# A change to a kernel

A Trainium2 kernel in raw Bass. Each change is traced through the code before it is run; then its result is given, and at the end why.

## The inputs

From the reference program:

~~~python
kernel_name = 'mk_vit_tower_cls_d1_tok_img768_r4_23d01a'
~~~

The reference program's inputs, by name, type and shape:

~~~text
x: float32 [64, 3, 112, 112]
cls_tok: float32 [1, 1, 192]
L0_tok_W: float32 [3840, 192]
L0_tok_b: float32 [192]
L0_tok_gamma: float32 [192]
L0_tok_beta: float32 [192]
L0_attn_Wq: float32 [192, 96]
L0_attn_Wk: float32 [192, 96]
L0_attn_Wv: float32 [192, 192]
L0_attn_Wgk1: float32 [192, 16]
L0_attn_Wgk2: float32 [16, 96]
L0_attn_bgk2: float32 [96]
L0_attn_Wg: float32 [192, 192]
L0_attn_o_norm_w: float32 [16]
L0_attn_Wo: float32 [192, 192]
L0_ffn_f_know: float32 [128, 192, 128]
L0_ffn_r_know: float32 [128, 128, 192]
L0_ffn_W_fk: float32 [192, 64]
L0_ffn_b_fk: float32 [64]
L0_ffn_W_rk: float32 [192, 64]
L0_ffn_b_rk: float32 [64]
L0_ffn_emb_fk: float32 [128, 64]
L0_ffn_emb_rk: float32 [128, 64]
~~~

## The kernel

This version passes the check below. Parts that the changes do not touch are left out, as marked.

~~~python
from contextlib import ExitStack
import numpy as np
import concourse.bass as bass
from concourse import mybir
from concourse.alu_op_type import AluOpType as ALU
ACT = mybir.ActivationFunctionType
F32, BF16 = mybir.dt.float32, mybir.dt.bfloat16
I32, U32, U16 = mybir.dt.int32, mybir.dt.uint32, mybir.dt.uint16
AX = mybir.AxisListType
B, C, HW, PATCH = 64, 3, 112, 16
GRID = HW // PATCH
NPATCH = GRID * GRID
T = NPATCH + 1
D, KD, H = 192, 96, 12
HK, HV = KD // H, D // H
LR = 16
DH = D // 2
PAIRS = B // 2
ROWS = 2 * T
PROWS = 2 * NPATCH
WIN = PATCH + 2
HALF = WIN // 2
KC = C * WIN
XW = HW + 2
EPS = 1e-5
GATE_DIV = 16.0
CLAMP = 43.0 * GATE_DIV
NTOK = B * T
NTILE = NTOK // 128
NN, R, DS, TOPK = 128, 128, 64, 4
GQ = 4
MAXT = (NTOK * TOPK + NN * 127) // 128
NG = -(-MAXT // GQ)
NG += NG % 2
SLOTS = NG * GQ * 128
SH = ((1, 1), (2, 2), (2, 0), (0, 2), (0, 0))
def vit_kernel(nc, x, cls_tok, tok_W, tok_b, tok_gamma, tok_beta, Wq, Wk, Wv, Wgk1, Wgk2, bgk2, Wg,
               o_norm_w, Wo, f_know, r_know, W_fk, b_fk, W_rk, b_rk, emb_fk, emb_rk, out):
    h1_d = nc.dram_tensor("h1_d", [NTOK, D], F32, kind="Internal").ap()
    xs_d = nc.dram_tensor("xs_d", [SLOTS, D], F32, kind="Internal").ap()
    hp_d = nc.dram_tensor("hp_d", [SLOTS, R], F32, kind="Internal").ap()
    hs_d = nc.dram_tensor("hs_d", [SLOTS, R], F32, kind="Internal").ap()
    op_d = nc.dram_tensor("op_d", [SLOTS, D], F32, kind="Internal").ap()
    out_d = out.rearrange("b t d -> (b t) d")
    with ExitStack() as top:
        def sbt(name, shape, dt=F32):
            return top.enter_context(nc.sbuf_tensor(name, shape, dt))
# ... lines 48 to 50 left out
        psum = [top.enter_context(nc.psum_tensor(f"bank{i}", [128, 512], F32)) for i in range(8)]
        sems = {}
        def S(name):
            if name not in sems:
                sems[name] = top.enter_context(nc.semaphore(name))
            return sems[name]
        def hold(eng, name, value, who):
            eng.wait_ge(S(name), value)
            eng.sem_inc(S(f"passed_{who}"), 1)
        K = dict(nc=nc, S=S, hold=hold, know=know, ident=ident, mhalf=mhalf, psum=psum, h1_d=h1_d, xs_d=xs_d,
# ... lines 61 to 64 left out
NCHUNK = (PAIRS - 2) // 2
KCH = 6
NMASK = 9
TAIL = NCHUNK * KCH
def part1(K, x, cls_tok, tok_W, tok_b, tok_gamma, tok_beta, Wq, Wk, Wv, Wgk1, Wgk2, bgk2, Wg, o_norm_w, Wo,
# ... lines 70 to 72 left out
    with ExitStack() as ctx:
        def sb(name, shape, dt=F32):
            return ctx.enter_context(nc.sbuf_tensor(name, shape, dt))
        S, hold = K["S"], K["hold"]
# ... lines 77 to 80 left out
        weff = sb("weff", [2 * KC, HALF, D])
        raw = sb("raw", [KC, 2, GRID, XW])
        img = sb("img", [2 * KC, 2, 2, GRID, HW])
        wq = sb("wq", [DH, 2, KD]); wk = sb("wk", [DH, 2, KD])
        wgk = sb("wgk", [DH, 2, KD]); wgk1T = sb("wgk1T", [LR, 2, DH])
        wgk1 = sb("wgk1", [DH, 2, LR]); wgk2 = sb("wgk2", [LR, KD])
        wv = sb("wv", [DH, 2, D]); wg = sb("wg", [DH, 2, D]); wo = sb("wo", [DH, 2, D])
        onw = sb("onw", [DH, 1]); bgk = sb("bgk", [KD, 1])
        tokb = sb("tokb", [128, D]); gam = sb("gam", [128, D]); bet = sb("bet", [128, D])
        causal = sb("causal", [128, T])
        headm = sb("headm", [KD, H])
        carry = sb("carry", [KD, 2, T])
        s0 = sb("s0", [128, D]); st6 = sb("st6", [128, 2, 6]); mv = sb("mv", [128, 2, 2])
        rs0 = sb("rs0", [128, 1]); rs1 = sb("rs1", [128, 1]); ve = sb("ve", [128, 2])
        xn0 = sb("xn0", [128, D]); xg = sb("xg", [128, D]); xn = sb("xn", [ROWS, D])
        hnT = sb("hnT", [DH, 2, 128])
        zz = sb("zz", [KD, ROWS]); mz = sb("mz", [KD, ROWS]); az = sb("az", [KD, ROWS]); ez = sb("ez", [KD, ROWS])
        lz = sb("lz", [KD, ROWS]); gl = sb("gl", [KD, 2, T]); gs = sb("gs", [KD, 2, T])
        dd = sb("dd", [KD, 2, T]); dc = sb("dc", [KD, 2, T]); eq = sb("eq", [KD, ROWS]); ek = sb("ek", [KD, ROWS])
        qt = sb("qt", [KD, 2, T]); kt = sb("kt", [KD, 2, 2, 64]); qx = sb("qx", [KD, 2, 2, H, T])
        vv = sb("vv", [128, 2, H, 2, HV]); att = sb("att", [128, 2, H, T])
        sq = sb("sq", [T, H * 2 * HV]); ms = sb("ms", [T, H * 2]); mse = sb("mse", [T, H * 2]); rso = sb("rso", [T, H * 2])
        on = sb("on", [T, 2, D]); eg = sb("eg", [DH, 2 * ROWS]); eg1 = sb("eg1", [DH, 2 * ROWS])
        sg = sb("sg", [DH, 2 * ROWS]); gate = sb("gate", [DH, 2, 2, ROWS]); oT = sb("oT", [DH, 2, 2, ROWS])
        ps_tok, ps_T, ps_qkg, ps_vg, ps_sa, ps_sb, ps_o, ps_wo = psum
        block = ctx.enter_context(nc.Block())
        N, DEPTH = PAIRS, 3
        T0 = 6
        def ticks(eng, body):
            for t in range(T0):
                body(t, t % 2, lambda d, t=t: 0 <= t - d < N, t)
            with eng.Fori(0, (N - T0) // 2) as j:
                for u in range(2):
                    body(T0 + u + 2 * j, u, lambda d: True, T0)
            for t in range(N, N + DEPTH):
                body(t, t % 2, lambda d, t=t: 0 <= t - d < N, t)
        @block.sync
        def _(eng):
# ... lines 119 to 132 left out
            def load_pair(i, u, first):
                if not first or i:
                    hold(eng, "img", i * 32, "sp")
                for b in range(2):
                    src = xr[:, :, bass.ds(i * 2 + b, 1), :, :]
                    for c in range(C):
                        p = c * WIN
                        eng.dma_start(raw[p + 1:p + 17, b, :, 1:1 + HW], src[c, :, 0]).then_inc(S("rows"), 16)
                    eng.dma_start(raw[0:KC:WIN, b, 1:GRID, 1:1 + HW],
                                  src[:, PATCH - 1, 0, 0:GRID - 1, :]).then_inc(S("rows"), 16)
                    eng.dma_start(raw[WIN - 1:KC:WIN, b, 0:GRID - 1, 1:1 + HW],
                                  src[:, 0, 0, 1:GRID, :]).then_inc(S("rows"), 16)
                hold(eng, "rows", i * 160 + 160, "sp")
                if not first:
# ... lines 147 to 154 left out
            eng.wait_ge(S("weff_done"), 1)
            eng.wait_ge(S("cst"), 9)
            pads = []
            for dst in (xs_d, hs_d):
# ... lines 159 to 161 left out
            def clear(flat, at, n, m):
                eng.dma_start(flat[:, bass.ds(at, n * m)].rearrange("p (n m) -> p n m", n=n),
                              zeros[:, 0:m].unsqueeze(1).to_broadcast([128, n, m])).then_inc(S("zeroed"), 16)
            with eng.Fori(0, NCHUNK) as j:
                for u in range(2):
# ... lines 167 to 178 left out
            for b in range(2):
                eng.dma_start(h1v[b, 1:T], h_res[b * NPATCH:(b + 1) * NPATCH, :, :]).then_inc(S("h1_out"), 16)
                eng.dma_start(h1v[b, 0:1], h_res[PROWS + b:PROWS + b + 1, :, :]).then_inc(S("h1_out"), 16)
            eng.wait_ge(S("h1_out"), 64)
            eng.wait_ge(S("know_in"), 32 * NCHUNK)
            eng.wait_ge(S("zeroed"), 32 * NCHUNK + 32)
        @block.gpsimd
        def _(eng):
            eng.memset(know[:, 0:5 * HALF * D], 0.0).then_inc(S("cleared"), 1)
            eng.memset(raw[:, :, :, :], 0.0).then_inc(S("img_clear"), 1)
            eng.memset(img[:, :, :, :, :], 0.0).then_inc(S("img_clear"), 1)
            eng.memset(zeros[:, :], 0.0).then_inc(S("cst"), 1)
            eng.memset(mhalf[:, :], -0.5).then_inc(S("cst"), 1)
            eng.memset(ident[:, :], 0.0).then_inc(S("cst"), 1)
            eng.memset(causal[:, :], 0.0).then_inc(S("cst"), 1)
            eng.memset(headm[:, :], 1.0).then_inc(S("cst"), 1)
            eng.memset(carry[:, :, :], 1.0).then_inc(S("cst"), 1)
            eng.memset(kt[:, :, :, :], 0.0).then_inc(S("cst"), 1)
            eng.memset(vv[:, :, :, :, :], 0.0).then_inc(S("cst"), 1)
            eng.memset(hnT[:, :, :], 0.0).then_inc(S("cst"), 1)
            eng.wait_ge(S("cst"), 9)
            done = 0
            def masked(tile, keep, fill, base, step, channel):
                nonlocal done
                if done:
                    eng.wait_ge(S("masks"), done)
                eng.affine_select(out=tile, in_=tile, compare_op=keep, fill=fill, base=base,
                                  pattern=[[step, tile.shape[1]]], channel_multiplier=channel).then_inc(S("masks"), 1)
                done += 1
# ... lines 208 to 215 left out
            eng.memset(carry[:, :, 0:1], 0.0).then_inc(S("masks"), 1)
            eng.memset(carry[:, :, NPATCH:T], 0.0).then_inc(S("masks"), 1)
            eng.wait_ge(S("masks"), NMASK)
            def power(dst, src, n, name):
                eng.tensor_tensor(dst, src, mhalf[0:src.shape[0], 0:n], ALU.pow).then_inc(S(name), 1)
            def tick(t, u, has, first):
                if has(3):
# ... lines 223 to 229 left out
                if has(1):
                    i = t - 1
                    eng.wait_ge(S("qt"), i + 1)
                    if first >= 3:
                        eng.wait_ge(S("scores"), i - 1)
                    for b in range(2):
                        eng.tensor_tensor(qx[:, 1 - u, b, :, :], qt[:, b, :].unsqueeze(1).to_broadcast([KD, H, T]),
                                          headm[:, :].unsqueeze(2).to_broadcast([KD, H, T]),
                                          ALU.mult).then_inc(S("qx"), 1)
            ticks(eng, tick)
        @block.scalar
        def _(eng):
            rowv = lambda v: v.rearrange("(o n) -> o n", o=1)
            for dst, src in ((tokb, tok_b), (gam, tok_gamma), (bet, tok_beta)):
                eng.dma_start(dst[:, :], rowv(src).to_broadcast([128, D])).then_inc(S("ld"), 16)
            eng.dma_start(h_res[PROWS:ROWS, :, :],
                          cls_tok.rearrange("a b d -> a (b d)").unsqueeze(1).to_broadcast([2, PAIRS, D])).then_inc(S("ld"), 16)
            for dst, src in ((wq, Wq), (wk, Wk), (wv, Wv), (wg, Wg), (wo, Wo), (wgk1, Wgk1)):
                eng.dma_start(dst[:, :, :], src.rearrange("(k p) n -> p k n", p=DH)).then_inc(S("ld"), 16)
            eng.dma_start(wgk2[:, :], Wgk2).then_inc(S("ld"), 16)
            eng.dma_start(bgk[:, :], bgk2.rearrange("(p o) -> p o", o=1)).then_inc(S("ld"), 16)
            for h in range(KD // HV):
                eng.dma_start(onw[h * HV:(h + 1) * HV, :], o_norm_w.rearrange("(p o) -> p o", o=1)).then_inc(S("ld"), 16)
            def tick(t, u, has, first):
                if has(1):
                    i = t - 1
                    eng.wait_ge(S("T1"), i + 1)
                    if first >= 2:
                        eng.wait_ge(S("proj"), i)
                    src = ps_T[0:DH, 0:2 * ROWS].rearrange("p (k c) -> p k c", k=2)
                    dst = hnT[:, :, 0:ROWS].rearrange("p k (b t) -> p k b t", b=2)
                    eng.activation(dst[:, :, :, 0:NPATCH], src[:, :, 0:PROWS].rearrange("p k (b t) -> p k b t", b=2),
                                   ACT.Copy).then_inc(S("hnT"), 1)
                    eng.activation(dst[:, :, :, NPATCH], src[:, :, PROWS:ROWS], ACT.Copy).then_inc(S("hnT"), 1)
                if has(3):
                    i = t - 3
                    eng.wait_ge(S("pv"), i + 1)
                    if first >= 4:
                        eng.wait_ge(S("ms"), i)
                    eng.activation(sq[:, :], ps_o[0:T, 0:2 * D], ACT.Square).then_inc(S("sq"), 1)
                if has(1):
                    i = t - 1
                    gk = ps_qkg[0:KD, 2 * ROWS:3 * ROWS]
# ... lines 273 to 285 left out
                    if first >= 2:
                        eng.wait_ge(S("eg1"), i)
                    eng.activation(eg[:, :], ps_vg[0:DH, D:D + 2 * ROWS], ACT.Exp, scale=-1.0).then_inc(S("eg"), 1)
                    if first >= 3:
                        eng.wait_ge(S("pv"), i - 1)
                    for b in range(2):
                        eng.activation(vv[64 * b:64 * b + 64, 1 - u, :, b, :],
                                       ps_vg[64 * b:64 * b + 64, 0:D].rearrange("p (h v) -> p h v", h=H),
                                       ACT.Copy).then_inc(S("vv"), 1)
                    eng.wait_ge(S("dc"), i + 1)
                    if first >= 2:
                        eng.wait_ge(S("qt"), i)
                        eng.wait_ge(S("kt"), i)
                    flat = dc[:, :, :].rearrange("p b t -> p (b t)")
                    eng.activation(ek[:, :], flat, ACT.Exp, scale=-1.0 / GATE_DIV).then_inc(S("ek"), 1)
# ... lines 301 to 303 left out
        def _(eng):
            eng.wait_ge(S("w_in"), 480)
            for n in range(4):
                a = stage[0:2 * KC, 0] if n == 0 else weff[:, :, :]
                if n:
                    eng.wait_ge(S("wsum"), n)
                eng.tensor_tensor(weff[:, :, :], a, stage[0:2 * KC, n + 1], ALU.add).then_inc(S("wsum"), 1)
            eng.wait_ge(S("wsum"), 4)
            eng.wait_ge(S("ld"), 16 * 18)
            eng.wait_ge(S("masks"), NMASK)
            eng.tensor_scalar(wo[:, :, :], wo[:, :, :], onw[:, 0:1], None, ALU.mult).then_inc(S("weff_done"), 1)
            eng.wait_ge(S("w1T"), 1)
            eng.tensor_copy(wgk1T[:, :, :], ps_T[0:LR, 0:D].rearrange("p (k c) -> p k c", k=2)).then_inc(S("w1Tc"), 1)
            eng.wait_ge(S("wgkps"), 1)
            eng.tensor_copy(wgk[:, :, :], ps_T[0:DH, 0:2 * KD].rearrange("p (k c) -> p k c", k=2)).then_inc(S("wgk"), 1)
            def norm_stats(src, rows, l, i):
                eng.bn_stats(st6[0:rows, l, :], src).then_inc(S(f"st{l}"), 1)
                hold(eng, f"st{l}", i + 1, "dve")
                eng.bn_aggr(mv[0:rows, l, :], st6[0:rows, l, :]).then_inc(S(f"mv{l}"), 1)
                eng.wait_ge(S(f"mv{l}"), i + 1)
                eng.tensor_scalar(ve[0:rows, l:l + 1], mv[0:rows, l, 1:2], EPS, None, ALU.add).then_inc(S(f"ve{l}"), 1)
            def tick(t, u, has, first):
                if has(3):
                    i = t - 3
                    eng.wait_ge(S("sq"), i + 1)
                    eng.tensor_reduce(ms[:, :], sq[:, :].rearrange("p (g v) -> p g v", v=HV), AX.X,
                                      ALU.add).then_inc(S("ms"), 1)
                    eng.wait_ge(S("ms"), i + 1)
                    eng.tensor_scalar(mse[:, :], ms[:, :], 1.0 / HV, EPS, ALU.mult, ALU.add).then_inc(S("mse"), 1)
                if has(2):
                    i = t - 2
                    if first >= 4:
                        eng.wait_ge(S("pv"), i - 1)
                    eng.wait_ge(S("scores"), i + 1)
                    for n, bank in enumerate((ps_sa, ps_sb)):
                        eng.tensor_tensor(att[:, u, 6 * n:6 * n + 6, :],
                                          bank[:, 0:300].rearrange("p (h t) -> p h t", h=6),
                                          causal[:, :].unsqueeze(1).to_broadcast([128, 6, T]),
                                          ALU.mult).then_inc(S("att"), 1)
                if has(3):
                    i = t - 3
                    eng.wait_ge(S("rso"), i + 1)
                    if first >= 4:
                        eng.wait_ge(S("T2"), i)
                    eng.tensor_tensor(on[:, :, :].rearrange("p b (h v) -> p h b v", h=H),
                                      ps_o[0:T, 0:2 * D].rearrange("p (h b v) -> p h b v", h=H, b=2),
                                      rso[:, :].rearrange("p (h b) -> p h b", h=H).unsqueeze(3).to_broadcast([T, H, 2, HV]),
                                      ALU.mult).then_inc(S("on"), 1)
                if has(0):
                    i = t
                    eng.wait_ge(S("tok"), i + 1)
                    eng.tensor_tensor(s0[0:PROWS, :], ps_tok[0:PROWS, 0:D], tokb[0:PROWS, :], ALU.add).then_inc(S("s0"), 1)
                    hold(eng, "s0", i + 1, "dve")
                    norm_stats(s0[0:PROWS, :], PROWS, 0, i)
                if has(3):
                    i = t - 3
                    eng.wait_ge(S("T2"), i + 1)
                    if first >= 5:
                        eng.wait_ge(S("wo"), i - 1)
                    src = ps_T[0:DH, 256:256 + 2 * ROWS].rearrange("p (k b t) -> p k b t", k=2, b=2)
                    gv = gate[:, 1 - u, :, :].rearrange("p k (b t) -> p k b t", b=2)
                    dst = oT[:, 1 - u, :, :]
                    eng.tensor_tensor(dst[:, :, 0:PROWS].rearrange("p k (b t) -> p k b t", b=2), src[:, :, :, 0:NPATCH],
                                      gv[:, :, :, 0:NPATCH], ALU.mult).then_inc(S("oT"), 1)
                    eng.tensor_tensor(dst[:, :, PROWS:ROWS], src[:, :, :, NPATCH], gv[:, :, :, NPATCH],
                                      ALU.mult).then_inc(S("oT"), 1)
                if has(0):
                    i = t
                    eng.wait_ge(S("rs0"), i + 1)
                    eng.tensor_scalar(xn0[0:PROWS, :], s0[0:PROWS, :], mv[0:PROWS, 0, 0:1], rs0[0:PROWS, 0:1],
                                      ALU.subtract, ALU.mult).then_inc(S("xn0"), 1)
                    eng.wait_ge(S("xn0"), i + 1)
                    eng.tensor_tensor(xg[0:PROWS, :], xn0[0:PROWS, :], gam[0:PROWS, :], ALU.mult).then_inc(S("xg"), 1)
                    eng.wait_ge(S("xg"), i + 1)
                    eng.tensor_tensor(h_res[0:PROWS, i, :], xg[0:PROWS, :], bet[0:PROWS, :], ALU.add).then_inc(S("h0"), 1)
                    hold(eng, "h0", i + 1, "dve")
                    norm_stats(h_res[0:ROWS, i, :], ROWS, 1, i)
                if has(1):
                    i = t - 1
                    eng.wait_ge(S("zz"), i + 1)
                    eng.tensor_scalar(mz[:, :], zz[:, :], 0.0, None, ALU.min).then_inc(S("mz"), 1)
                    eng.wait_ge(S("mz"), i + 1)
                    eng.wait_ge(S("lz"), i + 1)
                    eng.tensor_tensor(gl[:, :, :].rearrange("p b t -> p (b t)"), mz[:, :], lz[:, :],
                                      ALU.subtract).then_inc(S("gl"), 1)
                    eng.wait_ge(S("gl"), i + 1)
                    eng.tensor_tensor(gl[:, :, 0:1], gl[:, :, 0:1], gl[:, :, NPATCH:T], ALU.add).then_inc(S("gl2"), 1)
                    eng.wait_ge(S("gl2"), i + 1)
                    eng.tensor_tensor_scan(gs[:, :, :].rearrange("p b t -> p (b t)"),
                                           carry[:, :, :].rearrange("p b t -> p (b t)"),
                                           gl[:, :, :].rearrange("p b t -> p (b t)"), 0.0, ALU.mult,
                                           ALU.add).then_inc(S("gs"), 1)
                    eng.wait_ge(S("gs"), i + 1)
                    eng.tensor_tensor(dd[:, :, :], gs[:, :, :], gs[:, :, T // 2 - 1:T // 2].to_broadcast([KD, 2, T]),
                                      ALU.subtract).then_inc(S("dd"), 1)
                    eng.wait_ge(S("dd"), i + 1)
                    if first >= 2:
                        eng.wait_ge(S("eq"), i)
                    eng.tensor_scalar(dc[:, :, :], dd[:, :, :], -CLAMP, CLAMP, ALU.max, ALU.min).then_inc(S("dc"), 1)
                    eng.wait_ge(S("eg"), i + 1)
                    eng.tensor_scalar(eg1[:, :], eg[:, :], 1.0, None, ALU.add).then_inc(S("eg1"), 1)
                if has(0):
                    i = t
                    eng.wait_ge(S("rs1"), i + 1)
                    if first >= 1:
                        eng.wait_ge(S("T1"), i)
                    eng.tensor_scalar(xn[:, :], h_res[0:ROWS, i, :], mv[0:ROWS, 1, 0:1], rs1[0:ROWS, 0:1],
                                      ALU.subtract, ALU.mult).then_inc(S("xn"), 1)
                if has(1):
                    i = t - 1
                    eng.wait_ge(S("eg1"), i + 1)
                    eng.reciprocal(sg[:, :], eg1[:, :]).then_inc(S("sg"), 1)
                    eng.wait_ge(S("ek"), i + 1)
                    if first >= 3:
                        eng.wait_ge(S("scores"), i - 1)
                    eng.tensor_tensor(kt[:, 1 - u, :, 0:T], ps_qkg[0:KD, ROWS:2 * ROWS].rearrange("p (b t) -> p b t", b=2),
                                      ek[:, :].rearrange("p (b t) -> p b t", b=2), ALU.mult).then_inc(S("kt"), 1)
                    eng.wait_ge(S("eq"), i + 1)
                    if first >= 2:
                        eng.wait_ge(S("qx"), 2 * i)
                    eng.scalar_tensor_tensor(out=qt[:, :, :], in0=ps_qkg[0:KD, 0:ROWS].rearrange("p (b t) -> p b t", b=2),
                                             scalar=float(HK) ** -0.5, in1=eq[:, :].rearrange("p (b t) -> p b t", b=2),
                                             op0=ALU.mult, op1=ALU.mult).then_inc(S("qt"), 1)
                    eng.wait_ge(S("sg"), i + 1)
                    eng.wait_ge(S("vv"), 2 * i + 2)
                    eng.tensor_tensor(gate[:, 1 - u, :, :], ps_vg[0:DH, D:D + 2 * ROWS].rearrange("p (k c) -> p k c", k=2),
                                      sg[:, :].rearrange("p (k c) -> p k c", k=2), ALU.mult).then_inc(S("gate"), 1)
                if has(3):
                    i = t - 3
                    eng.wait_ge(S("wo"), i + 1)
                    eng.tensor_tensor(h_res[0:ROWS, i, :], h_res[0:ROWS, i, :], ps_wo[0:ROWS, 0:D],
                                      ALU.add).then_inc(S("h1"), 1)
            ticks(eng, tick)
        @block.tensor
        def _(eng):
# ... lines 439 to 448 left out
            def tick(t, u, has, first):
                if has(1):
                    i = t - 1
                    eng.wait_ge(S("xn"), i + 1)
                    if first >= 2:
                        eng.wait_ge(S("hnT"), 2 * i)
                    for k in range(2):
                        last = eng.transpose(ps_T[0:DH, k * ROWS:(k + 1) * ROWS], xn[:, k * DH:(k + 1) * DH],
                                             ident[0:ROWS, 0:ROWS])
                    last.then_inc(S("T1"), 1)
                if has(3):
                    i = t - 3
                    eng.wait_ge(S("att"), 2 * i + 2)
                    eng.wait_ge(S("vv"), 2 * i + 2)
                    if first >= 4:
                        eng.wait_ge(S("on"), i)
                    for h in range(H):
                        last = eng.matmul(ps_o[0:T, h * 2 * HV:(h + 1) * 2 * HV], att[:, 1 - u, h, :],
                                          vv[:, 1 - u, h, :, :], start=True, stop=True)
                    last.then_inc(S("pv"), 1)
                if has(2):
                    i = t - 2
                    eng.wait_ge(S("qx"), 2 * i + 2)
                    eng.wait_ge(S("kt"), i + 1)
                    if first >= 3:
                        eng.wait_ge(S("att"), 2 * i)
                    for b in range(2):
                        for n, bank in enumerate((ps_sa, ps_sb)):
                            last = eng.matmul(bank[64 * b:64 * b + 64, 0:300], kt[:, u, b, :],
                                              qx[:, u, b, 6 * n:6 * n + 6, :], start=True, stop=True)
                    last.then_inc(S("scores"), 1)
                if has(0):
                    i = t
                    eng.wait_ge(S("img"), 32 * i + 32)
                    if first >= 1:
                        eng.wait_ge(S("s0"), i)
                    for v in range(HALF):
                        lhs = img[:, u, :, :, :].rearrange("p b y w -> p (b y w)")[:, v:v + PATCH * (PROWS - 1) + 1:PATCH]
                        last = eng.matmul(ps_tok[0:PROWS, 0:D], lhs, weff[:, v, :], start=(v == 0), stop=(v == HALF - 1))
                    last.then_inc(S("tok"), 1)
                if has(1):
                    i = t - 1
                    eng.wait_ge(S("hnT"), 2 * i + 2)
                    if first >= 2:
                        eng.wait_ge(S("qt"), i)
                        eng.wait_ge(S("kt"), i)
                    for slot, w in ((2, wgk), (1, wk), (0, wq)):
                        for k in range(2):
                            last = eng.matmul(ps_qkg[0:KD, slot * ROWS:(slot + 1) * ROWS], w[:, k, :], hnT[:, k, 0:ROWS],
                                              start=(k == 0), stop=(k == 1))
                    last.then_inc(S("gkps"), 1)
                    if first >= 2:
                        eng.wait_ge(S("gate"), i)
                        eng.wait_ge(S("vv"), 2 * i)
                    for m in range(2):
                        for k in range(2):
                            eng.matmul(ps_vg[0:DH, D + m * ROWS:D + (m + 1) * ROWS], wg[:, k, m * DH:(m + 1) * DH],
                                       hnT[:, k, 0:ROWS], start=(k == 0), stop=(k == 1))
                    for k in range(2):
                        for b in range(2):
                            last = eng.matmul(ps_vg[64 * b:64 * b + 64, 0:D], hnT[:, k, T * b:T * b + 64],
                                              wv[:, k, :], start=(k == 0), stop=(k == 1))
                    last.then_inc(S("proj"), 1)
                if has(3):
                    i = t - 3
                    hold(eng, "on", i + 1, "pe")
                    if first >= 4:
                        hold(eng, "oT", 2 * i, "pe")
                    for b in range(2):
                        for k in range(2):
                            c = 256 + k * ROWS + b * T
                            last = eng.transpose(ps_T[0:DH, c:c + T], on[:, b, k * DH:(k + 1) * DH], ident[0:T, 0:T])
                    last.then_inc(S("T2"), 1)
                    eng.wait_ge(S("oT"), 2 * i + 2)
                    if first >= 4:
                        eng.wait_ge(S("h1"), i)
                    for k in range(2):
                        last = eng.matmul(ps_wo[0:ROWS, 0:D], oT[:, 1 - u, k, :], wo[:, k, :], start=(k == 0), stop=(k == 1))
                    last.then_inc(S("wo"), 1)
            ticks(eng, tick)
def part2(K, f_know, r_know, W_fk, b_fk, W_rk, b_rk, emb_fk, emb_rk):
    nc, S, hold, know, ident, mhalf, psum = (K[k] for k in ("nc", "S", "hold", "know", "ident", "mhalf", "psum"))
# ... lines 531 to 535 left out
    HT = NT4 // 2
    IDX, EXPS, ZS, REC = 0, 8, 16, 18
    with ExitStack() as ctx:
        def sb(name, shape, dt=F32):
            return ctx.enter_context(nc.sbuf_tensor(name, shape, dt))
# ... lines 541 to 549 left out
        before = sb("before", [128, 128], BF16)
# ... lines 551 to 569 left out
        def ticks(eng, body, depth, n=N, t0=T0):
            for t in range(t0):
                body(t, t % 2, lambda d, t=t: 0 <= t - d < n, t)
            with eng.Fori(0, (n - t0) // 2) as j:
                for u in range(2):
                    body(t0 + u + 2 * j, (t0 + u) % 2, lambda d: True, t0)
            for t in range(n, n + depth):
                body(t, t % 2, lambda d, t=t: 0 <= t - d < n, t)
# ... lines 578 to 587 left out
        def xg_of(r, u):
            return xg[:, u, :, :].rearrange("p q d -> p (q d)")[:, 0:GQ * width_in[r]].rearrange(
                "p (q d) -> p q d", q=GQ)
        def eo_of(r, u):
            return eo[:, u, :, :].rearrange("p q d -> p (q d)")[:, 0:GQ * width_out[r]].rearrange(
                "p (q d) -> p q d", q=GQ)
# ... lines 594 to 600 left out
            def group_rows(dram, g):
                return dram[bass.ds(g * (GQ * 128), GQ * 128), :].rearrange("(q p) d -> p q d", p=128)
# ... lines 603 to 605 left out
                def tick(t, u, has, first, r=r):
                    if has(0):
                        if first >= 2:
                            hold(eng, f"xTp{r}", t - 1, "sp")
                        eng.dma_start(xg_of(r, u), group_rows(sorted_in[r], t)).then_inc(S(f"rows_in{r}{u}"), 16)
                    if has(2):
                        g = t - 2
                        hold(eng, f"eoA{r}", g + 1, "sp")
                        hold(eng, f"eoV{r}", g + 1, "sp")
                        eng.dma_start(group_rows(sorted_out[r], g), eo_of(r, u)).then_inc(S(f"rows_out{r}{u}"), 16)
# ... lines 616 to 622 left out
            def tick(t, u, has, first):
                if has(0):
                    if first >= 2:
                        hold(eng, "y", t - 1, "sp")
                    eng.dma_start(resid[:, u, :], h1_d[bass.ds(t * 128, 128), :]).then_inc(S(f"resid{u}"), 16)
                if has(1):
                    i = t - 1
                    hold(eng, "y", i + 1, "sp")
                    eng.dma_start(out_d[bass.ds(i * 128, 128), :], rows_out[:, 1 - u, :]).then_inc(S(f"out{1 - u}"), 16)
# ... lines 632 to 635 left out
        def _(eng):
# ... lines 637 to 652 left out
            def tick(t, u, has, first):
                if has(0):
                    eng.wait_ge(S("veb"), t + 1)
                    eng.tensor_tensor(rs[:, :], ve[:, :], mhalf[:, 0:1], ALU.pow).then_inc(S("rsb"), 1)
            ticks(eng, tick, 2)
            eng.wait_ge(S("ordered"), 1)
            def scatter(r, u, n_pos, n_rows, row_sem, dram, width):
                hold(eng, f"pos{r}", n_pos, "pool")
                hold(eng, row_sem, n_rows, "pool")
                for j in range(TOPK):
                    eng.indirect_dma_start(
                        out=dram, out_offset=bass.IndirectOffsetOnAxis(ap=posI[:, r, u, j:j + 1], axis=0),
                        in_=rows_out[:, u, 0:width], in_offset=None).then_inc(S(f"scat{r}{u}"), 16)
            def gather(u, dram, width, sem):
                for j in range(TOPK):
                    eng.indirect_dma_start(
                        out=got[:, u, j, 0:width], out_offset=None, in_=dram,
                        in_offset=bass.IndirectOffsetOnAxis(ap=gposI[:, u, j:j + 1], axis=0)).then_inc(S(f"{sem}{u}"), 16)
            def tick(t, u, has, first):
                if has(0):
                    scatter(0, u, t + 1, t + 1, "staged", sorted_in[0], D)
# ... lines 674 to 676 left out
            def tick(t, u, has, first):
                if has(0):
                    hold(eng, "gpos", t + 1, "pool")
                    if first >= 2:
                        hold(eng, "mix", 4 * (t - 1), "pool")
                    gather(u, sorted_out[0], R, "gath")
                if has(1):
                    scatter(1, 1 - u, t, 4 * t, "mix", sorted_in[1], R)
# ... lines 685 to 687 left out
            def tick(t, u, has, first):
                if has(0):
                    hold(eng, "gpos", N + t + 1, "pool")
                    if first >= 2:
                        hold(eng, "y", t - 1, "pool")
                    gather(u, sorted_out[1], D, "gathy")
            ticks(eng, tick, 0)
        @block.scalar
        def _(eng):
# ... lines 697 to 709 left out
            eng.activation(embT[:, :, :], psum[4][:, 0:2 * NN].rearrange("p (r n) -> p r n", r=2),
                           ACT.Copy).then_inc(S("embT"), 1)
            def tick(t, u, has, first):
                if has(2):
                    i = t - 2
                    eng.wait_ge(S("rankp"), i + 1)
                    eng.activation(rank[:, i, :], psum[0][:, 0:2 * NN], ACT.Copy).then_inc(S("rank"), 1)
                if has(1):
                    i = t - 1
# ... lines 719 to 721 left out
                    eng.activation(lg[:, :, :], psum[1][:, 0:2 * NN].rearrange("p (r n) -> p r n", r=2),
                                   ACT.Copy).then_inc(S("lg"), 1)
                if has(0):
                    eng.wait_ge(S("T3"), t + 1)
                    if first >= 1:
                        eng.wait_ge(S("qp"), t)
                    eng.activation(hT2[:, :, :], psum[2][0:DH, 0:256].rearrange("p (k c) -> p k c", k=2),
                                   ACT.Copy).then_inc(S("hT2"), 1)
                    eng.activation(hn2[:, t, :], xn2[:, :], ACT.Copy).then_inc(S("hn2"), 1)
                if has(1):
                    i = t - 1
# ... lines 733 to 749 left out
            def tick(t, u, has, first):
                if has(0):
                    if first >= 2:
                        eng.wait_ge(S(f"scat0{u}"), 64 * (t // 2) if isinstance(t, int) else (t - u) * 32)
                    eng.activation(rows_out[:, u, :], hn2[:, t, :], ACT.Copy).then_inc(S("staged"), 1)
            ticks(eng, tick, 0)
            for r in range(2):
                def tick(t, u, has, first, r=r):
                    if has(0):
# ... lines 759 to 761 left out
                        eng.activation(xT[0:DH if r == 0 else 128, u, 0:512 if r == 0 else 256],
                                       psum[0][0:DH if r == 0 else 128, 0:512 if r == 0 else 256],
                                       ACT.Copy).then_inc(S(f"xTA{r}"), 1)
                    if has(1):
                        g = t - 1
# ... lines 767 to 769 left out
                        eng.activation(eo_of(r, 1 - u)[:, 0:2, :],
                                       psum[2 + 2 * (1 - u)][:, 0:2 * width_out[r]].rearrange("p (q d) -> p q d", q=2),
                                       ACT.Copy).then_inc(S(f"eoA{r}"), 1)
                ticks(eng, tick, 1, NG, G0)
        @block.vector
        def _(eng):
# ... lines 776 to 779 left out
            eng.wait_ge(S("enr"), 1)
            eng.tensor_scalar(einv[:, :], enr[:, :], 1e-8, None, ALU.add).then_inc(S("einv"), 1)
            eng.wait_ge(S("einv"), 1)
            eng.reciprocal(enr[:, :], einv[:, :]).then_inc(S("einv"), 1)
            eng.wait_ge(S("einv"), 2)
            for r in range(2):
                eng.tensor_scalar(emb[:, r, :], emb[:, r, :], enr[:, r:r + 1], None, ALU.mult).then_inc(S("embn"), 1)
            eng.wait_ge(S("cst3"), 3)
            eng.wait_ge(S("h1c"), 16)
            def tick(t, u, has, first):
                if has(0):
# ... lines 791 to 793 left out
                    eng.wait_ge(S("mvb"), t + 1)
                    eng.tensor_scalar(ve[:, :], mv[:, 1:2], EPS, None, ALU.add).then_inc(S("veb"), 1)
                if has(1):
                    i = t - 1
# ... lines 798 to 802 left out
                    eng.wait_ge(S("m8"), 2 * i + 2)
                    eng.tensor_scalar(negm[:, :], m8[:, :, 0], -1.0, None, ALU.mult).then_inc(S("negm"), 1)
                    for r in range(2):
                        eng.max_index(i8[:, r, :], m8[:, r, :], lg[:, r, :]).then_inc(S("idx"), 1)
# ... lines 807 to 811 left out
                if has(0):
# ... lines 813 to 816 left out
                    eng.tensor_scalar(xn2[:, :], h1c[:, t, :], mv[:, 0:1], rs[:, 0:1], ALU.subtract,
                                      ALU.mult).then_inc(S("xn2"), 1)
                if has(1):
                    i = t - 1
# ... lines 821 to 823 left out
                    for r in range(2):
                        for j in range(TOPK):
                            eng.tensor_scalar(oh[:, j, r, :], colb[:, :], rec[:, IDX + 4 * r + j:IDX + 4 * r + j + 1],
                                              None, ALU.is_equal).then_inc(S("oh"), 1)
                    eng.wait_ge(S("e4"), 2 * i + 2)
                    eng.tensor_copy(recs[:, i, :], rec[:, :]).then_inc(S("recs"), 1)
            ticks(eng, tick, 2)
            eng.wait_ge(S("recs"), N)
            e_all = recs[:, :, EXPS:EXPS + 8].rearrange("p n (r j) -> p n r j", r=2)
            eng.tensor_reduce(se[:, :, :], e_all, AX.X, ALU.add).then_inc(S("w"), 1)
            eng.wait_ge(S("w"), 1)
            eng.scalar_tensor_tensor(out=zs[:, :, :], in0=recs[:, :, ZS:REC], scalar=1e-8, in1=se[:, :, :],
                                     op0=ALU.mult, op1=ALU.add).then_inc(S("w"), 1)
            eng.wait_ge(S("w"), 2)
            eng.reciprocal(rw[:, :, :], zs[:, :, :]).then_inc(S("w"), 1)
            eng.wait_ge(S("w"), 3)
            for r in range(2):
                eng.tensor_tensor(wts[:, :, r, :], e_all[:, :, r, :],
                                  rw[:, :, r:r + 1].to_broadcast([128, N, TOPK]), ALU.mult).then_inc(S("w"), 1)
            eng.wait_ge(S("ranku"), N)
            eng.wait_ge(S("rank"), N)
# ... lines 845 to 871 left out
            def positions(r, i, u, i_done):
                eng.wait_ge(S("ro"), N * r + i_done) if i_done is not None or r else None
                eng.tensor_tensor(ro[:, :], rank[:, i, r * NN:(r + 1) * NN], off[:, r, :], ALU.add).then_inc(S("ro"), 1)
                eng.wait_ge(S("ro"), N * r + i + 1)
                for j in range(TOPK):
                    eng.scalar_tensor_tensor(out=pjs[:, j, :], in0=col[:, :],
                                             scalar=recs[:, i, IDX + 4 * r + j:IDX + 4 * r + j + 1], in1=ro[:, :],
                                             op0=ALU.is_equal, op1=ALU.mult,
                                             accum_out=posf[:, j:j + 1]).then_inc(S("pj"), 1)
                eng.wait_ge(S("pj"), 4 * (N * r + i + 1))
                eng.tensor_copy(posI[:, r, u, :], posf[:, :]).then_inc(S(f"pos{r}"), 1)
                eng.tensor_copy(pos_all[:, i, r, :], posf[:, :]).then_inc(S("pall"), 1)
            def tick(t, u, has, first):
                if has(0):
                    if first >= 2:
                        eng.wait_ge(S(f"scat0{u}"), 64 * (t // 2) if isinstance(t, int) else (t - u) * 32)
                    positions(0, t, u, t if first >= 1 else None)
# ... lines 889 to 1046 left out
_INS = ["x", "cls_tok", "L0_tok_W", "L0_tok_b", "L0_tok_gamma", "L0_tok_beta", "L0_attn_Wq", "L0_attn_Wk",
# ... lines 1048 to 1050 left out
_OUTS = [((B, T, D), "float32")]
def kernel(**inputs):
# ... lines 1053 to 1058 left out
    for name in _INS:
        a = _np.ascontiguousarray(inputs[name])
        arrays[f"in_{name}_dram"] = a
        args.append(nc.dram_tensor(f"in_{name}_dram", a.shape, _mybir.dt.from_np(a.dtype), kind="ExternalInput").ap())
    for i, (shape, dtype) in enumerate(_OUTS):
        dt = _mybir.dt.from_np(_np.dtype(dtype))
        args.append(nc.dram_tensor(f"out_{i}_dram", shape, dt, kind="ExternalOutput").ap())
# ... lines 1066 to 1070 left out
~~~

## The check

Each version is built for the chip and then run in the instruction-level simulator with its race detector on. The run must end, and the outputs must be finite and agree with the reference within bounds. A version can fail by a data race, a semaphore race, a deadlock, NaN or inf, wrong values, a read of memory that it has not written, or a refusal by the build. The simulator fills memory that was never written with NaN and refuses most reads of bytes that still belong to an earlier tile.

## Change 1, to the kernel above

~~~diff
--- before.py
+++ after.py
@@ -93,7 +93,7 @@
         s0 = sb("s0", [128, D]); st6 = sb("st6", [128, 2, 6]); mv = sb("mv", [128, 2, 2])
         rs0 = sb("rs0", [128, 1]); rs1 = sb("rs1", [128, 1]); ve = sb("ve", [128, 2])
         xn0 = sb("xn0", [128, D]); xg = sb("xg", [128, D]); xn = sb("xn", [ROWS, D])
-        hnT = sb("hnT", [DH, 2, 128])
+        hnT = sb("hnT", [DH, 2, 2, 64])
         zz = sb("zz", [KD, ROWS]); mz = sb("mz", [KD, ROWS]); az = sb("az", [KD, ROWS]); ez = sb("ez", [KD, ROWS])
         lz = sb("lz", [KD, ROWS]); gl = sb("gl", [KD, 2, T]); gs = sb("gs", [KD, 2, T])
         dd = sb("dd", [KD, 2, T]); dc = sb("dc", [KD, 2, T]); eq = sb("eq", [KD, ROWS]); ek = sb("ek", [KD, ROWS])
@@ -195,7 +195,7 @@
             eng.memset(carry[:, :, :], 1.0).then_inc(S("cst"), 1)
             eng.memset(kt[:, :, :, :], 0.0).then_inc(S("cst"), 1)
             eng.memset(vv[:, :, :, :, :], 0.0).then_inc(S("cst"), 1)
-            eng.memset(hnT[:, :, :], 0.0).then_inc(S("cst"), 1)
+            eng.memset(hnT[:, :, :, :], 0.0).then_inc(S("cst"), 1)
             eng.wait_ge(S("cst"), 9)
             done = 0
             def masked(tile, keep, fill, base, step, channel):
@@ -257,10 +257,9 @@
                     if first >= 2:
                         eng.wait_ge(S("proj"), i)
                     src = ps_T[0:DH, 0:2 * ROWS].rearrange("p (k c) -> p k c", k=2)
-                    dst = hnT[:, :, 0:ROWS].rearrange("p k (b t) -> p k b t", b=2)
-                    eng.activation(dst[:, :, :, 0:NPATCH], src[:, :, 0:PROWS].rearrange("p k (b t) -> p k b t", b=2),
+                    eng.activation(hnT[:, :, :, 0:NPATCH], src[:, :, 0:PROWS].rearrange("p k (b t) -> p k b t", b=2),
                                    ACT.Copy).then_inc(S("hnT"), 1)
-                    eng.activation(dst[:, :, :, NPATCH], src[:, :, PROWS:ROWS], ACT.Copy).then_inc(S("hnT"), 1)
+                    eng.activation(hnT[:, :, :, NPATCH], src[:, :, PROWS:ROWS], ACT.Copy).then_inc(S("hnT"), 1)
                 if has(3):
                     i = t - 3
                     eng.wait_ge(S("pv"), i + 1)
@@ -330,16 +329,6 @@
                                       ALU.add).then_inc(S("ms"), 1)
                     eng.wait_ge(S("ms"), i + 1)
                     eng.tensor_scalar(mse[:, :], ms[:, :], 1.0 / HV, EPS, ALU.mult, ALU.add).then_inc(S("mse"), 1)
-                if has(2):
-                    i = t - 2
-                    if first >= 4:
-                        eng.wait_ge(S("pv"), i - 1)
-                    eng.wait_ge(S("scores"), i + 1)
-                    for n, bank in enumerate((ps_sa, ps_sb)):
-                        eng.tensor_tensor(att[:, u, 6 * n:6 * n + 6, :],
-                                          bank[:, 0:300].rearrange("p (h t) -> p h t", h=6),
-                                          causal[:, :].unsqueeze(1).to_broadcast([128, 6, T]),
-                                          ALU.mult).then_inc(S("att"), 1)
                 if has(3):
                     i = t - 3
                     eng.wait_ge(S("rso"), i + 1)
@@ -355,18 +344,6 @@
                     eng.tensor_tensor(s0[0:PROWS, :], ps_tok[0:PROWS, 0:D], tokb[0:PROWS, :], ALU.add).then_inc(S("s0"), 1)
                     hold(eng, "s0", i + 1, "dve")
                     norm_stats(s0[0:PROWS, :], PROWS, 0, i)
-                if has(3):
-                    i = t - 3
-                    eng.wait_ge(S("T2"), i + 1)
-                    if first >= 5:
-                        eng.wait_ge(S("wo"), i - 1)
-                    src = ps_T[0:DH, 256:256 + 2 * ROWS].rearrange("p (k b t) -> p k b t", k=2, b=2)
-                    gv = gate[:, 1 - u, :, :].rearrange("p k (b t) -> p k b t", b=2)
-                    dst = oT[:, 1 - u, :, :]
-                    eng.tensor_tensor(dst[:, :, 0:PROWS].rearrange("p k (b t) -> p k b t", b=2), src[:, :, :, 0:NPATCH],
-                                      gv[:, :, :, 0:NPATCH], ALU.mult).then_inc(S("oT"), 1)
-                    eng.tensor_tensor(dst[:, :, PROWS:ROWS], src[:, :, :, NPATCH], gv[:, :, :, NPATCH],
-                                      ALU.mult).then_inc(S("oT"), 1)
                 if has(0):
                     i = t
                     eng.wait_ge(S("rs0"), i + 1)
@@ -400,8 +377,6 @@
                     if first >= 2:
                         eng.wait_ge(S("eq"), i)
                     eng.tensor_scalar(dc[:, :, :], dd[:, :, :], -CLAMP, CLAMP, ALU.max, ALU.min).then_inc(S("dc"), 1)
-                    eng.wait_ge(S("eg"), i + 1)
-                    eng.tensor_scalar(eg1[:, :], eg[:, :], 1.0, None, ALU.add).then_inc(S("eg1"), 1)
                 if has(0):
                     i = t
                     eng.wait_ge(S("rs1"), i + 1)
@@ -411,8 +386,22 @@
                                       ALU.subtract, ALU.mult).then_inc(S("xn"), 1)
                 if has(1):
                     i = t - 1
+                    eng.wait_ge(S("eg"), i + 1)
+                    eng.tensor_scalar(eg1[:, :], eg[:, :], 1.0, None, ALU.add).then_inc(S("eg1"), 1)
                     eng.wait_ge(S("eg1"), i + 1)
                     eng.reciprocal(sg[:, :], eg1[:, :]).then_inc(S("sg"), 1)
+                if has(2):
+                    i = t - 2
+                    if first >= 4:
+                        eng.wait_ge(S("pv"), i - 1)
+                    eng.wait_ge(S("scores"), i + 1)
+                    for n, bank in enumerate((ps_sa, ps_sb)):
+                        eng.tensor_tensor(att[:, u, 6 * n:6 * n + 6, :],
+                                          bank[:, 0:300].rearrange("p (h t) -> p h t", h=6),
+                                          causal[:, :].unsqueeze(1).to_broadcast([128, 6, T]),
+                                          ALU.mult).then_inc(S("att"), 1)
+                if has(1):
+                    i = t - 1
                     eng.wait_ge(S("ek"), i + 1)
                     if first >= 3:
                         eng.wait_ge(S("scores"), i - 1)
@@ -424,6 +413,20 @@
                     eng.scalar_tensor_tensor(out=qt[:, :, :], in0=ps_qkg[0:KD, 0:ROWS].rearrange("p (b t) -> p b t", b=2),
                                              scalar=float(HK) ** -0.5, in1=eq[:, :].rearrange("p (b t) -> p b t", b=2),
                                              op0=ALU.mult, op1=ALU.mult).then_inc(S("qt"), 1)
+                if has(3):
+                    i = t - 3
+                    eng.wait_ge(S("T2"), i + 1)
+                    if first >= 5:
+                        eng.wait_ge(S("wo"), i - 1)
+                    src = ps_T[0:DH, 256:256 + 2 * ROWS].rearrange("p (k b t) -> p k b t", k=2, b=2)
+                    gv = gate[:, 1 - u, :, :].rearrange("p k (b t) -> p k b t", b=2)
+                    dst = oT[:, 1 - u, :, :]
+                    eng.tensor_tensor(dst[:, :, 0:PROWS].rearrange("p k (b t) -> p k b t", b=2), src[:, :, :, 0:NPATCH],
+                                      gv[:, :, :, 0:NPATCH], ALU.mult).then_inc(S("oT"), 1)
+                    eng.tensor_tensor(dst[:, :, PROWS:ROWS], src[:, :, :, NPATCH], gv[:, :, :, NPATCH],
+                                      ALU.mult).then_inc(S("oT"), 1)
+                if has(1):
+                    i = t - 1
                     eng.wait_ge(S("sg"), i + 1)
                     eng.wait_ge(S("vv"), 2 * i + 2)
                     eng.tensor_tensor(gate[:, 1 - u, :, :], ps_vg[0:DH, D:D + 2 * ROWS].rearrange("p (k c) -> p k c", k=2),
@@ -466,6 +469,36 @@
                         last = eng.matmul(ps_o[0:T, h * 2 * HV:(h + 1) * 2 * HV], att[:, 1 - u, h, :],
                                           vv[:, 1 - u, h, :, :], start=True, stop=True)
                     last.then_inc(S("pv"), 1)
+                if has(0):
+                    i = t
+                    eng.wait_ge(S("img"), 32 * i + 32)
+                    if first >= 1:
+                        eng.wait_ge(S("s0"), i)
+                    for v in range(HALF):
+                        lhs = img[:, u, :, :, :].rearrange("p b y w -> p (b y w)")[:, v:v + PATCH * (PROWS - 1) + 1:PATCH]
+                        last = eng.matmul(ps_tok[0:PROWS, 0:D], lhs, weff[:, v, :], start=(v == 0), stop=(v == HALF - 1))
+                    last.then_inc(S("tok"), 1)
+                if has(1):
+                    i = t - 1
+                    eng.wait_ge(S("hnT"), 2 * i + 2)
+                    if first >= 2:
+                        eng.wait_ge(S("qt"), i)
+                        eng.wait_ge(S("kt"), i)
+                    for slot, w in ((2, wgk), (1, wk), (0, wq)):
+                        for k in range(2):
+                            last = eng.matmul(ps_qkg[0:KD, slot * ROWS:(slot + 1) * ROWS], w[:, k, :], hnT[:, k, :, 0:T],
+                                              start=(k == 0), stop=(k == 1))
+                    last.then_inc(S("gkps"), 1)
+                    if first >= 2:
+                        eng.wait_ge(S("gate"), i)
+                        eng.wait_ge(S("vv"), 2 * i)
+                    for m in range(2):
+                        for k in range(2):
+                            eng.matmul(ps_vg[0:DH, D + m * ROWS:D + (m + 1) * ROWS], wg[:, k, m * DH:(m + 1) * DH],
+                                       hnT[:, k, :, 0:T], start=(k == 0), stop=(k == 1))
+                    for k in range(2):
+                        last = eng.matmul(ps_vg[:, 0:D], hnT[:, k, :, :], wv[:, k, :], start=(k == 0), stop=(k == 1))
+                    last.then_inc(S("proj"), 1)
                 if has(2):
                     i = t - 2
                     eng.wait_ge(S("qx"), 2 * i + 2)
@@ -477,38 +510,6 @@
                             last = eng.matmul(bank[64 * b:64 * b + 64, 0:300], kt[:, u, b, :],
                                               qx[:, u, b, 6 * n:6 * n + 6, :], start=True, stop=True)
                     last.then_inc(S("scores"), 1)
-                if has(0):
-                    i = t
-                    eng.wait_ge(S("img"), 32 * i + 32)
-                    if first >= 1:
-                        eng.wait_ge(S("s0"), i)
-                    for v in range(HALF):
-                        lhs = img[:, u, :, :, :].rearrange("p b y w -> p (b y w)")[:, v:v + PATCH * (PROWS - 1) + 1:PATCH]
-                        last = eng.matmul(ps_tok[0:PROWS, 0:D], lhs, weff[:, v, :], start=(v == 0), stop=(v == HALF - 1))
-                    last.then_inc(S("tok"), 1)
-                if has(1):
-                    i = t - 1
-                    eng.wait_ge(S("hnT"), 2 * i + 2)
-                    if first >= 2:
-                        eng.wait_ge(S("qt"), i)
-                        eng.wait_ge(S("kt"), i)
-                    for slot, w in ((2, wgk), (1, wk), (0, wq)):
-                        for k in range(2):
-                            last = eng.matmul(ps_qkg[0:KD, slot * ROWS:(slot + 1) * ROWS], w[:, k, :], hnT[:, k, 0:ROWS],
-                                              start=(k == 0), stop=(k == 1))
-                    last.then_inc(S("gkps"), 1)
-                    if first >= 2:
-                        eng.wait_ge(S("gate"), i)
-                        eng.wait_ge(S("vv"), 2 * i)
-                    for m in range(2):
-                        for k in range(2):
-                            eng.matmul(ps_vg[0:DH, D + m * ROWS:D + (m + 1) * ROWS], wg[:, k, m * DH:(m + 1) * DH],
-                                       hnT[:, k, 0:ROWS], start=(k == 0), stop=(k == 1))
-                    for k in range(2):
-                        for b in range(2):
-                            last = eng.matmul(ps_vg[64 * b:64 * b + 64, 0:D], hnT[:, k, T * b:T * b + 64],
-                                              wv[:, k, :], start=(k == 0), stop=(k == 1))
-                    last.then_inc(S("proj"), 1)
                 if has(3):
                     i = t - 3
                     hold(eng, "on", i + 1, "pe")
~~~

### Trace

1. Hunks in order.
- `hnT` goes from `[DH, 2, 128]` to `[DH, 2, 2, 64]`; its memset follows.
- ACT writes `hnT[:, :, :, 0:NPATCH]` and `hnT[:, :, :, NPATCH]` directly, still from `ps_T`.
- DVE: `att` (`ps_sa`, `ps_sb`) moves from after `mse` to after `sg`. `oT` (`ps_T`, `gate`) moves from after `s0` to between `qt` and `gate`. `eg1` moves from after `dc` to after `xn`.
- PE: `tok`, `gkps` and `proj` now precede `scores`. The q/k/g operands become `hnT[:, k, :, 0:T]`. Four value matmuls become two, into `ps_vg[:, 0:D]` with `hnT[:, k, :, :]`.

2. Layout of `hnT`. Both shapes hold 256 fp32 per partition, so space is unchanged. The memset is still one increment: zeros, mhalf, ident, causal, headm, carry, kt, vv, hnT make 9, matching `eng.wait_ge(S("cst"), 9)`. ACT fills tokens 0..48 and 49 of each image. Columns 50..63 stay at the memset zero, so the 128-column stationary read touches no unwritten byte. The destination is [96, 2, 2, 49] against a source of the same shape, then [96, 2, 2] against [96, 2, 2].

3. Are the new matmul operands legal and equal in value? `hnT[:, k, :, 0:T]` gives 2*50 = 100 moving columns in order (b, t), the order of the 100 output columns. The kernel already feeds multi-dimensional moving operands, as in `qx[:, u, b, 6 * n:6 * n + 6, :]`. The stationary `hnT[:, k, :, :]` is 2*64 = 128 contiguous elements, within the 128 stationary columns; output partition 64b + t is token t of image b, where `vv` reads it. Partitions 50..63 and 114..127 now hold zeros. Formerly 50..63 held image 1's rows, multiplied by `att` rows that come from the zero columns 50..63 of `kt`. The values used do not change.

4. Accumulation bits in `ps_vg`. The gate groups use columns 192..391 and each finishes before the next begins. The value group then starts with k=0 over 128 partitions and adds with k=1, with no other start between. The Trainium skill's PSUM page says a `first_mm` clears bits, not data, over the bank and written quadrants. The finished gate data therefore stays, and 392 columns fit one bank.

5. Does the new order deadlock? Take tick t=10. PE: T1(9), pv(7), tok(10), gkps/proj(9), scores(8), T2(7), wo(7). DVE: ms/mse(7), on(7), s0(10), h0(10), the gl..dc chain(9), xn(10), eg1/sg(9), att(8), kt/qt(9), oT(7), gate(9), h1(7).
- T1(9) needs xn(9) from tick 9. pv(7) needs att(7), on(6) and vv(7), all from earlier ticks.
- on(7) needs rso, fed by mse(7), fed by sq(7), fed by pv(7). s0(10) needs tok(10), which follows T1(9) and pv(7).
- gkps(9) needs hnT(9), qt(8), kt(8). proj(9) needs gate(8), vv(8). All are earlier or come from T1(9).
- eg1(9) needs eg(9) from `ps_vg`; DVE has already issued dc(9), so ACT can go past `wait_ge(S("dc"), i + 1)`. xn(10) needs rs1(10) and T1 at 10, which is T1(9).
- att(8) needs scores(8), which follows proj(9) and waits for qx(8), kt(8), att at 16: all from tick 9.
- kt(9) needs ek(9) and scores at 8, i.e. through 7. qt(9) needs qx at 18, through pair 8.
- oT(7) needs T2(7), after scores(8); T2 needs on(7) and oT at 14. wo(7) then waits for oT(7), and DVE waits for nothing later of PE before it.
No cycle appears. The omitted ACT and Pool lines are not guessed at.

6. First and last trips. t=0 has only tok(0) and the norms. t=1 adds T1(0) and proj(0). At t=2, scores(0) needs qx(0) and kt(0) from tick 1, and att(0) follows. At t=3, pv(0), T2(0) and oT(0) run. At t=5, oT(2) waits for wo at 1, wo(0) from tick 3. At t=32..34 the has(0), then has(1), then has(2) parts drop out; scores(31) at t=33 needs only tick 32, and pv(31) at t=34 needs att(31) from tick 33.

7. Bank conflicts in `ps_T`. T1(t-1) follows wo(t-4), which waited for oT(t-4), so no DVE read is left. T2(t-3) follows PE's `eng.wait_ge(S("hnT"), 2 * i + 2)`, so ACT's reads are done. oT(t-3) waits for T2(t-3), so DVE does not meet ACT there either. The bank closes.

8. Other banks. `ps_sa`/`ps_sb`: scores(i) waits for att at 2i. `ps_o`: on(i) reads after sq through rso, and pv waits for on at i. `ps_vg`: gate waits for both vv copies, which follow eg on ACT; the next writes wait for gate and vv. `ps_qkg`: PE waits for qt and kt. `ps_tok`: PE waits for s0. None relied on the old position of scores.

9. Double buffers in SBUF. att(8) writes slot 0 last read by pv(6), awaited by pv at i-1 = 7. kt(9) and qx(9) write slot 1 last read by scores(7), awaited at 8. vv(9) overwrites the slot of vv(7); ACT waits for pv at 8, which is pv(7), earlier in this PE tick. The oT slot waits for wo.

10. Is `gate` overwritten under oT? In tick 10 oT(7) reads slot 1 and gate(9) writes slot 1. Read-before-write order is kept, but the two are now neighbours with only waits on `sg` and `vv` between, neither covering oT(7). This is write-after-read on one engine. The VectorE page describes a next op that normally starts after the pipe empties, while a next op that is not held starts earlier; its measured failure is read-after-write. A write in an in-order streaming datapath follows the earlier instruction's reads. Formerly DVE's wait on its own later `xn0` separated the two. The page does not state write-after-read explicitly, so this closes on FIFO order with some risk left in the race detector.

11. Read-after-write on DVE after the moves. sg waits for eg1; gate waits for sg; oT reads a gate slot written two ticks before, with many waits on later DVE results between. The gate(7) wait chain through PE's proj(8) also covers it.

12. Forecast: no cycle, bank conflict or unwritten read follows from the printed lines. The riskiest access is the gate write directly behind oT, closed by DVE program order; next is the 128-column value matmul, closed by `eng.memset(hnT[:, :, :, :], 0.0)`. A pass is expected, with a data race as the remaining doubt.

Verdict before the run: it passes the check (chance of passing: 82 in 100).

### Result

The version failed with a data race.

~~~text
RaceCondition: Single-core race (core 0)
WRITE(gate) without proper synchronization with prior op READ(gate) which is DVE instruction #91, but this WRITE is only synchronized with DVE instructions through #86.
Prior Instruction I-916 : DVE TensorTensor wait:S[T2]>=1 out=[dt.float32@oT_set:[[400, 96], [100, 2], [1, 98]]] in=[dt.float32@bank1_set+256:[[512, 96], [50, 4], [1, 49]], dt.float32@gate_set:[[400, 96], [50, 4], [1, 49]]] op=AluOpType.mult  update:S[oT]++1
Current Instruction I-920 : DVE TensorTensor wait:S[vv]>=6 out=[dt.float32@gate_set:[[400, 96], [1, 200]]] in=[dt.float32@bank3_set+192:[[512, 96], [1, 200]], dt.float32@sg_set:[[200, 96], [1, 200]]] op=AluOpType.mult  update:S[gate]++1
~~~

## Trying a fix

Step 10 names this pair. At t=3, `oT`(0) is #91, and the `gate` write waiting for `vv` at 6 is pair 2. Its `sg` wait reaches only #86, the reciprocal. A wait on `oT` at `2 * (i - 1)`, covering both reads of pair i-2, must precede `gate`.

~~~diff
--- before.py
+++ after.py
@@ -428,4 +428,6 @@
                 if has(1):
                     i = t - 1
+                    if first >= 3:
+                        eng.wait_ge(S("oT"), 2 * (i - 1))
                     eng.wait_ge(S("sg"), i + 1)
                     eng.wait_ge(S("vv"), 2 * i + 2)
~~~

Two increments per pair make `2 * (i - 1)` equal the count through pair i-2, so both `gate` reads have ended. In every tick with the guard, those increments come earlier on DVE, after `T2`, which needs nothing of this `gate`; no cycle appears. Later `oT` increments follow the wait in DVE order. The doubt left is a second race that this early stop hid; the other reused buffers have waits, so a pass is likely. Chance of passing: 88 in 100.

The patched version passed the check.

The run confirms that waiting on `oT` orders both reads of pair i-2 before the `gate` write, and that no second fault showed; the patched version was not run on a chip. It cures the fault, since the wait asks for exactly those reads. It gives up any overlap of the second `oT` with `gate` on DVE and keeps the whole reordering.

## Why change 1 failed

The deciding rule comes from the message: a read by an earlier DVE instruction does not count as finished by program order. A later write of the same bytes by DVE needs an explicit drain, or a wait that cannot pass before the read's own increment, or that of a later DVE compute instruction, has come, either directly or through another engine that waited for it.

Before the change, `oT` stood ahead of `xn0`, the mz..dc chain and `sg`, so DVE's waits on those later results covered its reads.

Harm on a chip is unclear. The Trainium skill's VectorE page says that an op that is not held starts earlier, but the failures it measured are read-after-write.

The trace in hindsight. Step 10 found the exact pair and noted "only waits on `sg` and `vv` between, neither covering oT(7)". It then closed it with "A write in an in-order streaming datapath follows the earlier instruction's reads". In-order issue was taken as completion, although the step itself quotes that a next op that is not held starts earlier.

The printed code showed how completion is established elsewhere: DVE waits between neighbouring instructions where the second reads the first's result, and guards such as `if first >= 2: eng.wait_ge(S("eq"), i)` protect reused buffers that another engine reads. The reuse of `gate` had no guard of its own before the move either; the order of the parts alone supplied the covering waits.

Step 12 repeats the false closure with "closed by DVE program order", though it rightly names this access as the riskiest. The layout of step 2, the bits of step 4 and the wait order of step 5 raised no fault in the patched version.

To carry over. When a move on VectorE puts a buffer's last read just before the next write of that slot, check that some wait or explicit drain reached before the write covers the reading instruction's own completion or a later one on that engine; program order does not satisfy this check.
